# Graph neural network over 3,125 nodes and 53,125 edges

A Trainium2 kernel in raw Bass, and a series of changes to it. Each change is traced through the code, then its result is given.

Each layer aggregates one table row per edge into nodes in `edge_pass`, which walks 104 groups of 512 edges as 26 turns over a ring of four slots. The Pool engine copies edge indices into `idxs` and gathers table rows into `g`, the vector engine builds one-hot tiles `oh`, and the tensor engine multiplies the two into one PSUM bank of `ps` per slot. The vector engine then adds each bank into a window of `n.acc` whose start is loaded into a register from `n.base`. Counting semaphores order all of this: `got` for gathers, `hot` for builds, `used` for finished matmuls and `added` for finished adds. Every `Phase` ends in an all-engine barrier that clears its own semaphores, and then frees its buffers.

## The inputs

The reference program's inputs, by name, type and shape:

~~~text
x: float32 [3125, 128]
src: int32 [53125]
dst: int32 [53125]
edge_type_16: int32 [53125]
edge_type_4: int32 [53125]
edge_weight: float32 [53125]
edge_weight1: float32 [53125, 1]
L0_gnn_W_agg: float32 [128, 256]
L0_gnn_b_agg: float32 [128]
L0_gnn_gamma: float32 [128]
L0_gnn_beta: float32 [128]
L1_gnn_W1: float32 [2, 128, 128]
L1_gnn_root1: float32 [128, 128]
L1_gnn_b1: float32 [128]
L1_gnn_W2: float32 [2, 128, 128]
L1_gnn_root2: float32 [128, 128]
L1_gnn_b2: float32 [128]
L2_gnn_Wr1: float32 [4, 128, 64]
L2_gnn_br1: float32 [4, 64]
L2_gnn_Wr2: float32 [4, 64, 64]
L2_gnn_br2: float32 [4, 64]
L2_gnn_Wr3: float32 [4, 64, 128]
L2_gnn_br3: float32 [4, 128]
L2_gnn_Wn1: float32 [640, 64]
L2_gnn_bn1: float32 [64]
L2_gnn_Wn2: float32 [64, 64]
L2_gnn_bn2: float32 [64]
L2_gnn_Wn3: float32 [64, 128]
L2_gnn_bn3: float32 [128]
L3_gnn_W_rel: float32 [3, 16, 128, 128]
L3_gnn_b_rel: float32 [3, 128]
L3_gnn_W_loop: float32 [3, 128, 128]
L3_gnn_W_gat: float32 [3, 128, 128]
L3_gnn_attn_l: float32 [3, 4, 32]
L3_gnn_attn_r: float32 [3, 4, 32]
L3_gnn_b_gat: float32 [3, 128]
L3_gnn_W_fuse: float32 [256, 128]
L3_gnn_b_fuse: float32 [128]
L3_gnn_W_gate: float32 [129, 128]
L3_gnn_b_gate: float32 [128]
~~~

## The kernel

This version passes the check below. Parts that the changes do not touch are left out, as marked.

~~~python
from contextlib import ExitStack
import concourse.bass as bass
from concourse import mybir
P = 128
F32 = mybir.dt.float32
I32 = mybir.dt.int32
ALU = mybir.AluOpType
ACT = mybir.ActivationFunctionType
AX_X = mybir.AxisListType.X
N = 3125
D = 128
E = 53125
NT = 26
NP = NT * P
TPG = 4
GE = TPG * P
NG = -(-E // GE)
GR = P
TILES = GR * TPG
WIN = P
RING = 4
TURNS = NG // RING
R4, R16 = 4, 16
H, DH = 4, 32
HID = 64
LAYERS = 3
EPS = 1e-5
BIG = 1.0e30
PAD_NODE = 4000
FIRST_SEM = 110
FIRST_GATHER_SEM = 200
CH = [(4 * q, min(4, NT - 4 * q)) for q in range(-(-NT // 4))]
NCH = len(CH)
class Phase:
    def __init__(self, nc, name):
        self.nc, self.name, self.stack = nc, name, ExitStack()
        self.sems = []
    def __enter__(self):
        return self
    def sem(self, name):
        s = self.nc.alloc_semaphore(f"{self.name}_{name}", num=FIRST_SEM + len(self.sems))
        self.sems.append(s)
        return s
    def sb(self, name, shape, dt=F32):
        return self.stack.enter_context(self.nc.sbuf_tensor(f"{self.name}_{name}", shape, dt))
    def ps(self, name, shape, dt=F32):
        return self.stack.enter_context(self.nc.psum_tensor(f"{self.name}_{name}", shape, dt))
    def __exit__(self, *exc):
        if exc[0] is None:
            self.nc.all_engine_barrier(sems_to_clear=range(FIRST_SEM, FIRST_SEM + len(self.sems)))
            for s in self.sems:
                self.nc.release_semaphore(s)
        self.stack.close()
class Link:
    def __init__(self, eng, sem):
        self.eng, self.sem, self.n = eng, sem, 0
    def mark(self, ins):
        self.n += 1
        ins.then_inc(self.sem, 1)
    def join(self):
        self.eng.wait_ge(self.sem, self.n)
    def __call__(self, ins):
        self.mark(ins)
        self.join()
class Net:
    pass
def chunk(t, c):
    return t[:, c[0] * P:(c[0] + c[1]) * P]
def chunk3(t, c):
    return chunk(t, c).rearrange("p (t d) -> p t d", d=D)
def rows(dram, c):
    return dram[c[0] * P:(c[0] + c[1]) * P].rearrange("(t p) d -> p t d", p=P)
def load_phase(nc, n, a):
    with Phase(nc, "load") as ph:
        loaded, zeroed, built, made = ph.sem("loaded"), ph.sem("zeroed"), ph.sem("built"), ph.sem("made")
        turned = ph.sem("turned")
        iota_i = ph.sb("iota_i", [P, P], I32)
        wagg = ph.sb("wagg", [P, 2 * D])
        wt = ph.ps("wt", [P, 2, D])
        full, rest = NG - 1, E - (NG - 1) * GE
        xt, xr = N // P, N % P
        def col(v):
            return v.rearrange("(p o) -> p o", o=1)
        def bcast(v):
            return v.rearrange("(o d) -> o d", o=1).to_broadcast([P, D])
        plain = [
            (wagg[:, :], a["L0_gnn_W_agg"]),
            (n.w1[:, 0:2, :], a["L1_gnn_W1"].rearrange("k c o -> c k o")), (n.w1[:, 2, :], a["L1_gnn_root1"]),
            (n.w2[:, 0:2, :], a["L1_gnn_W2"].rearrange("k c o -> c k o")), (n.w2[:, 2, :], a["L1_gnn_root2"]),
            (n.wr1[:, :, :], a["L2_gnn_Wr1"].rearrange("r c o -> c r o")),
            (n.wr2[:, :, :], a["L2_gnn_Wr2"].rearrange("r c o -> c r o")),
            (n.wr3[:, :, :], a["L2_gnn_Wr3"].rearrange("r c o -> c r o")),
            (n.wn1[:, :, :], a["L2_gnn_Wn1"].rearrange("(k c) o -> c k o", c=D)),
            (n.wn2[:, :], a["L2_gnn_Wn2"]), (n.wn3[:, :], a["L2_gnn_Wn3"]),
# ... lines 95 to 129 left out
        with nc.allow_non_contiguous_dma(reason="bias vectors, one element per partition"), nc.Block() as block:
            @block.sync
            def _(sp):
                sp.wait_ge(zeroed, 4)
                for dst, src in after_zero:
                    sp.dma_start(dst, src).then_inc(loaded, 16)
                sp.wait_ge(loaded, 16 * (len(plain) + len(after_zero)))
            @block.scalar
            def _(act):
                for dst, src in plain:
                    act.dma_start(dst, src).then_inc(loaded, 16)
                act.wait_ge(turned, 1)
                nc.scalar.copy(n.wagg_t[:, :, :], wt[:, :, :]).then_inc(made, 1)
            @block.vector
            def _(dve):
                nc.vector.memset(n.x[:, :], 0.0).then_inc(zeroed, 1)
                nc.vector.memset(n.erow_i[:, :, :], 0).then_inc(zeroed, 1)
                dve.wait_ge(zeroed, 2)
                nc.vector.memset(n.erow_i[:, 1, :], PAD_NODE).then_inc(zeroed, 1)
                nc.vector.memset(n.erow_w[:, :, :], 0.0).then_inc(zeroed, 1)
                nc.vector.memset(n.ones[:, :], 1.0).then_inc(made, 1)
                nc.vector.memset(n.eps[:, :], EPS).then_inc(made, 1)
                dve.wait_ge(built, 2)
                nc.vector.tensor_copy(n.iota[:, :], iota_i[:, :]).then_inc(made, 1)
            @block.gpsimd
            def _(pool):
                nc.gpsimd.memset(n.ident[:, :], 0.0).then_inc(built, 1)
                nc.gpsimd.iota(iota_i[:, :], pattern=[[1, P]], base=0, channel_multiplier=0).then_inc(built, 1)
                pool.wait_ge(built, 2)
                nc.gpsimd.affine_select(out=n.ident[:, :], in_=n.ident[:, :], compare_op=ALU.not_equal, fill=1.0,
                                        base=0, pattern=[[-1, P]], channel_multiplier=1).then_inc(built, 1)
            @block.tensor
            def _(pe):
                pe.wait_ge(built, 3)
                pe.wait_ge(loaded, 16 * (len(plain) + len(after_zero)))
                for k in range(2):
                    t = nc.tensor.transpose(wt[:, k, :], wagg[:, k * D:(k + 1) * D], n.ident[:, :])
                t.then_inc(turned, 1)
def edge_phase(nc, n):
    with Phase(nc, "edge") as ph:
# ... lines 170 to 178 left out
        wsum = ph.sb("wsum", [P, 1])
        turn = ph.ps("turn", [P, 6, TPG, P])
        ends_t = ph.ps("ends_t", [P, 4, P])
        fields = [f[:, 0, :], idx4[:, :], idx16[:, :], dstc[:, :], dstl[:, :], n.erow_w[:, 1, :]]
        cols = [n.c_src, n.c_i4, n.c_i16, n.c_dst, n.c_dstl, n.c_u]
        with nc.Block() as block:
            @block.vector
            def _(dve):
# ... lines 187 to 205 left out
                for k, c in enumerate(cols):
                    dve.wait_ge(turned, k + 1)
                    v.tensor_copy(c[:, :].rearrange("p (g k) -> p k g", k=TPG), turn[:, k, :, :]).then_inc(taken, 1)
                dve.wait_ge(turned, 7)
                dve.wait_ge(ready, 1)
# ... lines 211 to 223 left out
            def _(pe):
                pe.wait_ge(ready, 1)
                for k, r in enumerate(fields):
                    for j in range(TPG):
                        t = nc.tensor.transpose(turn[:, k, j, :], r[:, j * P:(j + 1) * P], n.ident[:, :])
                    t.then_inc(turned, 1)
                nc.tensor.transpose(ends_t[0:H, 0, :], ends[:, 0, :], n.ident[:, :])
                nc.tensor.transpose(ends_t[0:H, 1, :], ends[:, 1, :], n.ident[:, :])
                nc.tensor.transpose(ends_t[0:H, 2, :], ends[:, 2, :], n.ident[:, :])
                nc.tensor.matmul(ends_t[:, 3, 0:1], n.ones[:, :], wsum[:, :], start=True, stop=True).then_inc(turned, 1)
# ... lines 234 to 248 left out
def norm_root(nc, act, sum_, root, var_ready, root_ready):
    act.wait_ge(var_ready, 1)
    nc.scalar.activation(root[:, 0, :], sum_[:, 3, :], ACT.Sqrt).then_inc(root_ready, 1)
def turn_and_store(nc, block, n, src, table, src_ready, turned, stored, ps):
    @block.tensor
    def _(pe):
        for q, c in enumerate(CH):
            pe.wait_ge(src_ready, q + 1)
            for j in range(c[1]):
                t = nc.tensor.transpose(ps[:, q, j, :], chunk(src, (c[0] + j, 1)), n.ident[:, :])
            t.then_inc(turned, 1)
    @block.sync
    def _(sp):
        for q, c in enumerate(CH):
            sp.wait_ge(src_ready, q + 1)
            sp.dma_start(rows(table, c), chunk3(src, c)).then_inc(stored, 16)
        sp.wait_ge(stored, 16 * NCH)
def norm_phase(nc, n, name, table):
    with Phase(nc, name) as ph:
        link_sem, var_ready, root_ready = ph.sem("link"), ph.sem("var"), ph.sem("root")
        h_ready, turned, stored = ph.sem("h_ready"), ph.sem("turned"), ph.sem("stored")
        sum_, root, sq = ph.sb("sum", [P, 4, NT]), ph.sb("rootv", [P, 2, NT]), ph.sb("sq", [P, 4, D])
        ps = ph.ps("ps", [P, NCH, 4, P])
        with nc.Block() as block:
            @block.vector
            def _(dve):
                link = Link(dve, link_sem)
                norm_steps(nc, ph, link, dve, n.x, n.hn, sum_, sq, root, var_ready, root_ready)
                for c in CH:
                    rstd = root[:, 1, c[0]:c[0] + c[1]].unsqueeze(2).to_broadcast([P, c[1], D])
                    nc.vector.scalar_tensor_tensor(out=chunk3(n.hn, c), in0=chunk3(n.hn, c), scalar=0.0, in1=rstd,
                                                   op0=ALU.max, op1=ALU.mult).then_inc(h_ready, 1)
            @block.scalar
            def _(act):
                norm_root(nc, act, sum_, root, var_ready, root_ready)
                for q, c in enumerate(CH):
                    act.wait_ge(turned, q + 1)
                    nc.scalar.copy(chunk3(n.ht, c), ps[:, q, 0:c[1], :])
            turn_and_store(nc, block, n, n.hn, table, h_ready, turned, stored, ps)
def edge_pass(nc, n, name, table, idx, width, mode):
    regions = {"degree": 2, "spline": 2, "plain": 1, "attend": 3}[mode]
    feats = min(width, D)
    with Phase(nc, name) as ph:
        idx_ready = [ph.sem(f"idx_ready{h}") for h in range(2)]
        got, got0 = n.got, n.got_count
        n.got_count += TURNS * 16 * TPG
        hot = [ph.sem(f"hot{s}") for s in range(RING)]
        used = [ph.sem(f"used{s}") for s in range(RING)]
        added = ph.sem("added")
        cleared, link_sem = ph.sem("cleared"), ph.sem("link")
        idxs = ph.sb("idxs", [P, 2, 2 * TPG], I32)
        g = ph.sb("g", [P, RING, TPG, width])
        oh = ph.sb("oh", [P, RING, TPG, WIN])
        ps = ph.ps("ps", [P, RING, 4 * P])
        if mode == "spline":
            ohw = ph.sb("ohw", [P, RING, TPG, 2, WIN])
        if mode == "attend":
            spread = [ph.sem(f"spread{s}") for s in range(RING)]
            scaled = [ph.sem(f"scaled{s}") for s in range(RING)]
            exs = ph.sb("exs", [P, RING, TPG, D])
            zs = ph.sb("zs", [P, RING, TPG, D])
            exg = n.ex[:, :].rearrange("p (t h) -> p t h", h=H)
        def build_ops():
            return 3 if mode == "spline" else 1
        with nc.Block() as block:
            @block.gpsimd
            def _(pool):
                with pool.Fori(1, TURNS + 1) as turn:
                    for s in range(RING):
                        half, j0 = s // 2, (s % 2) * TPG
                        if s % 2 == 0:
                            pool.wait_ge(got[s], turn * (16 * TPG) + (got0 - 16 * TPG))
                            pool.wait_ge(got[s + 1], turn * (16 * TPG) + (got0 - 16 * TPG))
                            pool.wait_ge(used[s], turn - 1)
                            nc.gpsimd.tensor_copy(idxs[:, half, :], idx[:, bass.ds(turn * (RING * TPG) + (s - RING) * TPG, 2 * TPG)]).then_inc(idx_ready[half], 1)
                        pool.wait_ge(cleared, 1)
                        if s % 2 == 0:
                            pool.wait_ge(idx_ready[half], turn)
                        else:
                            pool.wait_ge(used[s], turn - 1)
                        for j in range(TPG):
                            pool.indirect_dma_start(g[:, s, j, :], None, table, bass.IndirectOffsetOnAxis(
                                ap=idxs[:, half, j0 + j:j0 + j + 1], axis=0)).then_inc(got[s], 16)
            @block.tensor
            def _(pe):
                with pe.Fori(0, TURNS) as i:
                    for s in range(RING):
                        pe.wait_ge(got[s], i * (16 * TPG) + (got0 + 16 * TPG))
                        pe.wait_ge(hot[s], i * build_ops() + build_ops())
                        pe.wait_ge(added, i * RING + max(0, s + 1 - RING))
                        if mode == "attend":
                            pe.wait_ge(spread[s], i + 1)
                            pe.wait_ge(scaled[s], i + 1)
                        for j in range(TPG):
                            first, last = j == 0, j == TPG - 1
                            if mode == "spline":
                                mm = nc.tensor.matmul(ps[:, s, 0:2 * WIN], g[:, s, j, :], ohw[:, s, j, :, :].rearrange("p a w -> p (a w)"),
                                                      start=first, stop=last)
                                continue
                            left = [g[:, s, j, 0:feats]]
                            if mode == "degree":
                                left.append(n.ones[:, :])
                            if mode == "attend":
                                left += [zs[:, s, j, :], exs[:, s, j, :]]
                            for r, lt in enumerate(left):
                                mm = nc.tensor.matmul(ps[0:feats, s, r * WIN:(r + 1) * WIN], lt, oh[:, s, j, :],
                                                      start=first and r == 0, stop=last, skip_group_check=True)
                        mm.then_inc(used[s], 1)
            @block.vector
            def _(dve):
                v = nc.vector
                v.memset(n.acc[:, 0:regions, :], 0.0).then_inc(cleared, 1)
                dve.wait_ge(cleared, 1)
                iota = n.iota[:, :].unsqueeze(1).to_broadcast([P, TPG, WIN])
                with dve.Fori(0, TURNS) as i:
                    def build(s):
                        tiles = bass.ds(i * (RING * TPG) + s * TPG, TPG)
                        dstl = n.c_dstl[:, tiles].unsqueeze(2).to_broadcast([P, TPG, WIN])
                        dve.wait_ge(used[s], i)
                        v.tensor_tensor(oh[:, s, :, :], iota, dstl, ALU.is_equal).then_inc(hot[s], 1)
                        if mode == "spline":
                            u = n.c_u[:, tiles].unsqueeze(2).to_broadcast([P, TPG, WIN])
                            dve.wait_ge(hot[s], i * 3 + 1)
                            v.tensor_tensor(ohw[:, s, :, 1, :], oh[:, s, :, :], u, ALU.mult).then_inc(hot[s], 1)
                            dve.wait_ge(hot[s], i * 3 + 2)
                            v.tensor_tensor(ohw[:, s, :, 0, :], oh[:, s, :, :], ohw[:, s, :, 1, :], ALU.subtract).then_inc(hot[s], 1)
                        if mode == "attend":
                            dve.wait_ge(got[s], i * (16 * TPG) + (got0 + 16 * TPG))
                            dve.wait_ge(spread[s], i + 1)
                            v.tensor_tensor(zs[:, s, :, :], g[:, s, :, D:2 * D], exs[:, s, :, :], ALU.mult).then_inc(scaled[s], 1)
                    def add(s):
                        base = nc.vector.value_load(n.base[0:1, bass.ds(i * RING + s, 1)], min_val=0, max_val=NP - WIN)
                        dve.wait_ge(used[s], i + 1)
                        dve.wait_ge(added, i * RING + s)
                        out = n.acc[0:feats, 0:regions, bass.ds(base, WIN)]
                        v.tensor_tensor(out, out, ps[0:feats, s, 0:regions * WIN].rearrange("p (r w) -> p r w", w=WIN),
                                        ALU.add).then_inc(added, 1)
                    for s in range(RING):
                        build(s)
                        if s:
                            add(s - 1)
                    add(RING - 1)
            if mode == "attend":
                @block.scalar
                def _(act):
                    with act.Fori(0, TURNS) as i:
                        for s in range(RING):
                            act.wait_ge(used[s], i)
                            w = exg[:, bass.ds(i * (RING * TPG) + s * TPG, TPG), :]
                            nc.scalar.copy(exs[:, s, :, :].rearrange("p t (h d) -> p t h d", d=DH),
                                           w.unsqueeze(3).to_broadcast([P, TPG, H, DH])).then_inc(spread[s], 1)
def mean_layer(nc, n):
    with Phase(nc, "mean") as ph:
        link_sem, var_ready, root_ready = ph.sem("link"), ph.sem("var"), ph.sem("root")
        agg_ready, mixed = ph.sem("agg_ready"), ph.sem("mixed")
        sum_, root, sq = ph.sb("sum", [P, 4, NT]), ph.sb("rootv", [P, 2, NT]), ph.sb("sq", [P, 4, D])
        ps = ph.ps("ps", [P, NCH, 4, P])
        agg, y = n.acc[:, 0, :], n.acc[:, 1, :]
        with nc.Block() as block:
            @block.vector
            def _(dve):
                v = nc.vector
                link = Link(dve, link_sem)
                for c in CH:
                    link(v.tensor_scalar(chunk(n.rdeg, c), chunk(y, c), 1.0, None, ALU.max))
                    link(v.reciprocal(chunk(n.rdeg, c), chunk(n.rdeg, c)))
                    v.tensor_tensor(chunk(agg, c), chunk(agg, c), chunk(n.rdeg, c), ALU.mult).then_inc(agg_ready, 1)
                for q, c in enumerate(CH):
                    dve.wait_ge(mixed, q + 1)
                    b = n.rowb[:, 0, :].unsqueeze(1).to_broadcast([P, c[1], D])
                    link(v.tensor_tensor(chunk3(y, c), ps[:, q, 0:c[1], :], b, ALU.add))
                    link(v.tensor_tensor(chunk3(y, c), chunk3(y, c), chunk3(n.hn, c), ALU.add))
                norm_steps(nc, ph, link, dve, y, y, sum_, sq, root, var_ready, root_ready)
                for c in CH:
                    rstd = root[:, 1, c[0]:c[0] + c[1]].unsqueeze(2).to_broadcast([P, c[1], D])
                    gamma = n.rowb[:, 1, :].unsqueeze(1).to_broadcast([P, c[1], D])
                    beta = n.rowb[:, 2, :].unsqueeze(1).to_broadcast([P, c[1], D])
                    link(v.tensor_tensor(chunk3(y, c), chunk3(y, c), rstd, ALU.mult))
                    link(v.tensor_tensor(chunk3(y, c), chunk3(y, c), gamma, ALU.mult))
                    link(v.tensor_tensor(chunk3(y, c), chunk3(y, c), beta, ALU.add))
                    link(v.scalar_tensor_tensor(out=chunk3(n.x, c), in0=chunk3(y, c), scalar=0.0, in1=chunk3(n.x, c),
                                                op0=ALU.max, op1=ALU.add))
            @block.scalar
            def _(act):
                norm_root(nc, act, sum_, root, var_ready, root_ready)
            @block.tensor
            def _(pe):
                for q, c in enumerate(CH):
                    pe.wait_ge(agg_ready, q + 1)
                    for j in range(c[1]):
                        t = (c[0] + j, 1)
                        nc.tensor.matmul(ps[:, q, j, :], chunk(n.ht, t), n.wagg_t[:, 0, :], start=True, stop=False)
                        mm = nc.tensor.matmul(ps[:, q, j, :], chunk(agg, t), n.wagg_t[:, 1, :], start=False, stop=True)
                    mm.then_inc(mixed, 1)
def spline_layer(nc, n, name, w, bias_row, table):
    with Phase(nc, name) as ph:
        link_sem, agg_ready, mixed = ph.sem("link"), ph.sem("agg_ready"), ph.sem("mixed")
        out_ready, turned, stored = ph.sem("out_ready"), ph.sem("turned"), ph.sem("stored")
        ps = ph.ps("ps", [P, NCH, 4, P])
        a0, a1 = n.acc[:, 0, :], n.acc[:, 1, :]
        with nc.Block() as block:
            @block.vector
            def _(dve):
                v = nc.vector
                link = Link(dve, link_sem)
                for c in CH:
                    v.tensor_tensor(chunk(a0, c), chunk(a0, c), chunk(n.rdeg, c), ALU.mult).then_inc(agg_ready, 1)
                    v.tensor_tensor(chunk(a1, c), chunk(a1, c), chunk(n.rdeg, c), ALU.mult).then_inc(agg_ready, 1)
                for q, c in enumerate(CH):
                    dve.wait_ge(mixed, q + 1)
                    b = n.rowb[:, bias_row, :].unsqueeze(1).to_broadcast([P, c[1], D])
                    ins = v.tensor_tensor(chunk3(n.hn, c), ps[:, q, 0:c[1], :], b, ALU.add)
                    if table is not None:
                        ins.then_inc(out_ready, 1)
                        continue
                    link(ins)
                    link(v.tensor_tensor(chunk3(n.x, c), chunk3(n.x, c), chunk3(n.hn, c), ALU.add))
            @block.tensor
            def _(pe):
                for q, c in enumerate(CH):
                    pe.wait_ge(agg_ready, 2 * q + 2)
                    for j in range(c[1]):
                        t = (c[0] + j, 1)
                        nc.tensor.matmul(ps[:, q, j, :], chunk(a0, t), w[:, 0, :], start=True, stop=False)
                        nc.tensor.matmul(ps[:, q, j, :], chunk(a1, t), w[:, 1, :], start=False, stop=False)
                        mm = nc.tensor.matmul(ps[:, q, j, :], chunk(n.ht, t), w[:, 2, :], start=False, stop=True)
                    mm.then_inc(mixed, 1)
                if table is not None:
                    for q, c in enumerate(CH):
                        pe.wait_ge(out_ready, q + 1)
                        for j in range(c[1]):
                            t = nc.tensor.transpose(ps[:, q, j, :], chunk(n.hn, (c[0] + j, 1)), n.ident[:, :])
                        t.then_inc(turned, 1)
            if table is not None:
                @block.scalar
                def _(act):
                    for q, c in enumerate(CH):
                        act.wait_ge(turned, q + 1)
                        nc.scalar.copy(chunk3(n.ht, c), ps[:, q, 0:c[1], :])
                @block.sync
                def _(sp):
                    for q, c in enumerate(CH):
                        sp.wait_ge(out_ready, q + 1)
                        sp.dma_start(rows(table, c), chunk3(n.hn, c)).then_inc(stored, 16)
                    sp.wait_ge(stored, 16 * NCH)
# ... lines 494 to 527 left out
            def _(act):
                stages = ((a1, n.br1, HID, 0), (a2, n.br2, HID, R4), (a3, n.br3, P, 0))
                for q, c in enumerate(CH):
                    w = c[1] * P
                    for k, (out, bias, rows_, bank) in enumerate(stages):
                        for r in range(R4):
                            act.wait_ge(made[k], R4 * q + r + 1)
                            if q:
                                act.wait_ge(made[k + 1], R4 * (q - 1) + r + 1)
                            nc.scalar.activation(out[:, r, 0:w], ps[0:rows_, bank + r, 0:w], ACT.Relu,
                                                 bias=bias[:, r:r + 1]).then_inc(kept[k], 1)
            @block.vector
            def _(dve):
                for q, c in enumerate(CH):
                    for r in range(R4):
                        dve.wait_ge(made[3], R4 * q + r + 1)
                        nc.vector.tensor_copy(m[:, c[0]:c[0] + c[1], r, :],
                                              ps[:, R4 + r, 0:c[1] * HID].rearrange("p (t o) -> p t o", o=HID)).then_inc(kept[3], 1)
            @block.sync
            def _(sp):
                out = table.rearrange("(t p r) o -> p t (r o)", p=P, r=R4)
                for q, c in enumerate(CH):
                    sp.wait_ge(kept[3], R4 * (q + 1))
                    sp.dma_start(out[:, c[0]:c[0] + c[1], :], m[:, c[0]:c[0] + c[1], :, :].rearrange("p t r o -> p t (r o)")).then_inc(stored, 16)
                sp.wait_ge(stored, 16 * NCH)
# ... lines 553 to 585 left out
            def _(act):
                for q, c in enumerate(CH):
                    w = c[1] * P
                    act.wait_ge(summed, q + 1)
                    if q >= 2:
                        act.wait_ge(made[1], q - 1)
                    nc.scalar.activation(q1[:, q % 2, 0:w], t0[:, q % 2, 0:w], ACT.Relu, bias=n.bn12[:, 0:1]).then_inc(kept[0], 1)
                    act.wait_ge(made[1], q + 1)
                    if q >= 2:
                        act.wait_ge(made[2], q - 1)
                    nc.scalar.activation(q2[:, q % 2, 0:w], ps[0:HID, 1, q % 2, 0:w], ACT.Relu, bias=n.bn12[:, 1:2]).then_inc(kept[1], 1)
# ... lines 597 to 615 left out
def table_phase(nc, n, l, w_rel, table, elr_table):
    with Phase(nc, f"tab{l}") as ph:
# ... lines 618 to 631 left out
        with nc.Block() as block:
            @block.tensor
            def _(pe):
                pe.wait_ge(loaded, 16)
                for t in range(NT):
                    for half in range(2):
                        u = 2 * t + half
                        if u >= 3:
                            if (u - 3) % 2 == 0:
                                pe.wait_ge(took_a, (u - 3) // 2 + 1)
                            else:
                                pe.wait_ge(took_b, (u - 3) // 2 + 1)
                        for b in range(2):
# ... lines 645 to 652 left out
            def _(act):
                for t in range(NT):
                    act.wait_ge(made, 3 * t + 1)
                    if t >= 2:
                        act.wait_ge(stored_h[t % 2], 16 * (t // 2))
                    nc.scalar.copy(st[:, t % 2, 0:1024], ps[:, (2 * t) % 3, :]).then_inc(took_a, 1)
                    act.wait_ge(took_z, t + 1)
                    act.dma_start(tab[t, :, :, D:2 * D], zst[:, t % 2, :].unsqueeze(1).to_broadcast([P, R16, D])).then_inc(stored_z[t % 2], 16)
                for k in range(2):
                    act.wait_ge(stored_z[k], 16 * (NT // 2))
            @block.vector
            def _(dve):
                v = nc.vector
                link = Link(dve, link_sem)
                for t in range(NT):
                    dve.wait_ge(made, 3 * t + 2)
                    if t >= 2:
                        dve.wait_ge(stored_h[t % 2], 16 * (t // 2))
                    v.tensor_copy(st[:, t % 2, 1024:2048], ps[:, (2 * t + 1) % 3, :]).then_inc(took_b, 1)
                    dve.wait_ge(made, 3 * t + 3)
                    if t >= 2:
                        dve.wait_ge(stored_z[t % 2], 16 * (t // 2))
                    v.tensor_copy(zst[:, t % 2, :], psz[:, t % 2, 0:D]).then_inc(took_z, 1)
                    link(v.tensor_tensor(prod[:, :, :], psz[:, t % 2, 0:D].unsqueeze(1).to_broadcast([P, 2, D]), n.attn[:, l, :, :], ALU.mult))
                    v.reduce_sum(elr[:, t, :], prod[:, :, :].rearrange("p s (h d) -> p (s h) d", d=DH), AX_X).then_inc(scores, 1)
                    dve.wait_ge(scores, t + 1)
            @block.sync
            def _(sp):
                sp.dma_start(wrel[:, :, :], w_rel[l].rearrange("r c o -> c r o")).then_inc(loaded, 16)
                for t in range(NT):
                    sp.wait_ge(took_a, t + 1)
                    sp.wait_ge(took_b, t + 1)
                    sp.dma_start(tab[t, :, :, 0:D], st[:, t % 2, :].rearrange("p (r o) -> p r o", o=D)).then_inc(stored_h[t % 2], 16)
                sp.wait_ge(scores, NT)
                sp.dma_start(elr_table.rearrange("(t p) c -> p t c", p=P), elr[:, :, :]).then_inc(stored_e, 16)
                sp.wait_ge(stored_e, 16)
                for k in range(2):
                    sp.wait_ge(stored_h[k], 16 * (NT // 2))
def score_pass(nc, n, l, elr_table):
    HT = 8
    turns = NG * TPG // (2 * HT)
    with Phase(nc, f"sc{l}") as ph:
        src_ready = [ph.sem(f"src_ready{h}") for h in range(2)]
        dst_ready = [ph.sem(f"dst_ready{h}") for h in range(2)]
        started = ph.sem("started")
        got, got0 = n.score_got, n.score_count
        n.score_count += turns * 32 * HT
        used = [ph.sem(f"used{h}") for h in range(2)]
        cleared = ph.sem("cleared")
        idxs = ph.sb("idxs", [P, 2, 2, HT], I32)
        g = ph.sb("g", [P, 2, 2, HT, 2 * H])
        with nc.Block() as block:
            @block.gpsimd
            def _(pool):
                with pool.Fori(0, turns) as i:
                    for h in range(2):
                        tiles = bass.ds(i * (2 * HT) + h * HT, HT)
                        pool.wait_ge(used[h], i)
                        nc.gpsimd.tensor_copy(idxs[:, h, 0, :], n.c_src[:, tiles]).then_inc(src_ready[h], 1)
                        nc.gpsimd.tensor_copy(idxs[:, h, 1, :], n.c_dst[:, tiles]).then_inc(dst_ready[h], 1)
                        for side, ready in enumerate((src_ready[h], dst_ready[h])):
                            pool.wait_ge(ready, i + 1)
                            pool.sem_inc(started, 1)
                            for j in range(HT):
                                pool.indirect_dma_start(g[:, h, side, j, :], None, elr_table, bass.IndirectOffsetOnAxis(
                                    ap=idxs[:, h, side, j:j + 1], axis=0)).then_inc(got[h], 16)
            @block.vector
            def _(dve):
                nc.vector.memset(n.ex[:, :], 0.0).then_inc(cleared, 1)
                dve.wait_ge(cleared, 1)
                with dve.Fori(0, turns) as i:
                    for h in range(2):
                        dve.wait_ge(got[h], i * (32 * HT) + (got0 + 32 * HT))
                        out = n.ex[:, :].rearrange("p (t h) -> p t h", h=H)[:, bass.ds(i * (2 * HT) + h * HT, HT), :]
                        nc.vector.tensor_tensor(out, g[:, h, 0, :, 0:H], g[:, h, 1, :, H:2 * H], ALU.add).then_inc(used[h], 1)
def softmax_phase(nc, n, l):
    with Phase(nc, f"sm{l}") as ph:
        link_sem, leaky_ready, turned, cut = ph.sem("link"), ph.sem("leaky"), ph.sem("turned"), ph.sem("cut")
        ends_ready, ends_turned, carry_ready, carry_turned = ph.sem("ends"), ph.sem("ends_t"), ph.sem("carry"), ph.sem("carry_t")
        grown, back, spare = ph.sem("grown"), ph.sem("back"), ph.sem("spare")
        r = ph.sb("r", [P, H, GE])
        fwd = ph.sb("fwd", [P, GE])
        bwd = ph.sb("bwd", [P, GE])
        ends = ph.sb("ends_v", [P, 2, H])
        runs = ph.sb("runs", [H, 2, GR])
        carry = ph.sb("carry_v", [H, 2, GR])
        carried = ph.sb("carried", [P, 2, H])
        ps = ph.ps("ps", [P, H, TPG, P])
        pb = ph.ps("pb", [P, H, TPG, P])
        x = n.ex[:, :]
        xv = x.rearrange("p (g k h) -> p g k h", k=TPG, h=H)
        with nc.Block() as block:
            @block.vector
            def _(dve):
                v = nc.vector
                link = Link(dve, link_sem)
                v.scalar_tensor_tensor(out=x, in0=x, scalar=0.2, in1=x, op0=ALU.mult, op1=ALU.max).then_inc(leaky_ready, 1)
                def scans(h, first, last):
                    line = ps[:, h, :, :].rearrange("p k e -> p (k e)")
                    link(v.tensor_tensor_scan(fwd[:, :], n.rf[:, :], line, first, ALU.add, ALU.max))
                    link(v.tensor_tensor_scan(bwd[:, ::-1], n.rb[:, ::-1], fwd[:, ::-1], last, ALU.add, ALU.max))
                    return line
                for h in range(H):
                    dve.wait_ge(turned, h + 1)
                    scans(h, -BIG, -BIG)
                    link.mark(v.tensor_copy(ends[:, 0, h:h + 1], bwd[:, 0:1]))
                    link.mark(v.tensor_copy(ends[:, 1, h:h + 1], fwd[:, GE - 1:GE]))
                    link.join()
                v.memset(carry[:, :, :], -BIG).then_inc(ends_ready, 1)
                dve.wait_ge(ends_turned, 1)
                dve.wait_ge(ends_ready, 1)
                link.mark(v.tensor_tensor_scan(runs[:, 0, :], n.seg[:, 1, :], pb[0:H, 0, 1, :], -BIG, ALU.add, ALU.max))
                link.mark(v.tensor_tensor_scan(runs[:, 1, ::-1], n.seg[:, 2, ::-1], pb[0:H, 0, 0, ::-1], -BIG, ALU.add, ALU.max))
                link.join()
                link.mark(v.tensor_tensor(carry[:, 0, 1:GR], runs[:, 0, 0:GR - 1], n.seg[:, 0, 1:GR], ALU.add))
                link.mark(v.tensor_tensor(carry[:, 1, 0:GR - 1], runs[:, 1, 1:GR], n.seg[:, 0, 1:GR], ALU.add))
                link.join()
                v.tensor_copy(runs[:, :, :], carry[:, :, :]).then_inc(carry_ready, 1)
                dve.wait_ge(carry_turned, 1)
                link(v.tensor_copy(carried[:, :, :], pb[:, 1, 0:2, 0:H]))
                for h in range(H):
                    line = scans(h, carried[:, 0, h:h + 1], carried[:, 1, h:h + 1])
                    v.tensor_tensor(r[:, h, :], line, bwd[:, :], ALU.subtract).then_inc(cut, 1)
                    dve.wait_ge(cut, h + 1)
                for h in range(H):
                    dve.wait_ge(back, h + 1)
                    link.mark(v.tensor_copy(xv[:, :, :, h].rearrange("p g k -> p k g"), pb[:, h, :, :]))
            @block.tensor
            def _(pe):
                pe.wait_ge(leaky_ready, 1)
                for h in range(H):
                    for k in range(TPG):
                        t = nc.tensor.transpose(ps[:, h, k, :], xv[:, :, k, h], n.ident[:, :])
                    t.then_inc(turned, 1)
                pe.wait_ge(ends_ready, 1)
                nc.tensor.transpose(pb[0:H, 0, 0, :], ends[:, 0, :], n.ident[:, :])
                nc.tensor.transpose(pb[0:H, 0, 1, :], ends[:, 1, :], n.ident[:, :]).then_inc(ends_turned, 1)
                pe.wait_ge(carry_ready, 1)
                nc.tensor.transpose(pb[:, 1, 0, 0:H], runs[:, 0, :], n.ident[0:H, 0:H])
                nc.tensor.transpose(pb[:, 1, 1, 0:H], runs[:, 1, :], n.ident[0:H, 0:H]).then_inc(carry_turned, 1)
                for h in range(H):
                    pe.wait_ge(grown, h + 1)
                    for k in range(TPG):
                        t = nc.tensor.transpose(pb[:, h, k, :], r[:, h, k * P:(k + 1) * P], n.ident[:, :])
                    t.then_inc(back, 1)
            @block.scalar
            def _(act):
                for h in range(H):
                    act.wait_ge(cut, h + 1)
                    nc.scalar.activation(r[:, h, :], r[:, h, :], ACT.Exp).then_inc(grown, 1)
def fuse_phase(nc, n, l, out):
    with Phase(nc, f"fuse{l}") as ph:
# ... lines 805 to 814 left out
        with nc.Block() as block:
            @block.vector
            def _(dve):
# ... lines 818 to 821 left out
                for q, c in enumerate(CH):
                    w = c[1] * P
                    link(v.tensor_scalar(chunk(a2, c), chunk(a2, c), 1e-30, None, ALU.max))
                    link(v.reciprocal(chunk(a2, c), chunk(a2, c)))
                    link(v.tensor_tensor(chunk(a1, c), chunk(a1, c), chunk(a2, c), ALU.mult))
# ... lines 827 to 832 left out
                    if gating:
                        dve.wait_ge(sig, q + 1)
                        link(v.tensor_tensor(gate[:, q % 2, 0:w], gate[:, q % 2, 0:w], hc[:, q % 2, 0:w], ALU.mult))
                        v.tensor_scalar(chunk(n.ht, c), gate[:, q % 2, 0:w], 0.0, None, ALU.max).then_inc(h_ready, 1)
                    if last:
                        dve.wait_ge(turned, q + 1)
# ... lines 839 to 865 left out
            def _(act):
                act.wait_ge(bias_ready, 1)
                for q, c in enumerate(CH):
                    w = c[1] * P
                    act.wait_ge(fused, q + 1)
                    if not gating:
                        nc.scalar.activation(chunk(n.ht, c), ps[:, 1, q % 2, 0:w], ACT.Relu, bias=n.cols[:, 6:7]).then_inc(hc_ready, 1)
                        continue
                    if q >= 2:
                        act.wait_ge(h_ready, q - 1)
                    nc.scalar.activation(hc[:, q % 2, 0:w], ps[:, 1, q % 2, 0:w], ACT.Identity, bias=n.cols[:, 6:7]).then_inc(hc_ready, 1)
                    act.wait_ge(gated, q + 1)
                    nc.scalar.activation(gate[:, q % 2, 0:w], ps[:, 2, q % 2, 0:w], ACT.Sigmoid, bias=gbias[:, 0:1]).then_inc(sig, 1)
            if last:
                @block.sync
                def _(sp):
                    n_dma = 0
                    for q, c in enumerate(CH):
                        sp.wait_ge(x_ready, q + 1)
                        full = min(c[1], max(0, N // P - c[0]))
                        if full:
                            sp.dma_start(rows(out, (c[0], full)), chunk3(n.x, (c[0], full))).then_inc(stored, 16)
                            n_dma += 1
                        if c[0] <= N // P < c[0] + c[1]:
                            sp.dma_start(out[N // P * P:N, :], chunk(n.x, (N // P, 1))[0:N % P, :]).then_inc(stored, 16)
                            n_dma += 1
                    sp.wait_ge(stored, 16 * n_dma)
def kernel_body(nc, a, out):
    n = Net()
    h_table = nc.dram_tensor("h_table", (NP, D), F32).ap()
    m_table = nc.dram_tensor("m_table", (NP * R4, HID), F32).ap()
    g_table = nc.dram_tensor("g_table", (NP * R16, 2 * D), F32).ap()
    elr_table = nc.dram_tensor("elr_table", (NP, 2 * H), F32).ap()
    n.got = [nc.alloc_semaphore(f"got{s}", num=FIRST_GATHER_SEM + s) for s in range(RING)]
    n.score_got = [nc.alloc_semaphore(f"score_got{h}", num=FIRST_GATHER_SEM + RING + h) for h in range(2)]
    n.got_count = n.score_count = 0
    with ExitStack() as ctx:
        def sb(name, shape, dt=F32):
            return ctx.enter_context(nc.sbuf_tensor(name, shape, dt))
# ... lines 905 to 920 left out
        with ExitStack() as rows_ctx:
            n.erow_i = rows_ctx.enter_context(nc.sbuf_tensor("erow_i", [P, 4, GE], I32))
            n.erow_w = rows_ctx.enter_context(nc.sbuf_tensor("erow_w", [P, 2, GE], F32))
# ... lines 924 to 944 left out
_INS = ['x', 'src', 'dst', 'edge_type_16', 'edge_type_4', 'edge_weight', 'edge_weight1',
# ... lines 946 to 951 left out
def kernel(**inputs):
# ... lines 953 to 958 left out
    for name in _INS:
        v = _np.ascontiguousarray(inputs[name])
        arrays[f"in_{name}_dram"] = v
        args[name] = nc.dram_tensor(f"in_{name}_dram", v.shape, _mybir.dt.from_np(v.dtype), kind="ExternalInput").ap()
    out = nc.dram_tensor("out_0_dram", (N, D), F32, kind="ExternalOutput").ap()
# ... lines 964 to 967 left out
~~~

## The check

Each version is built for the chip and then run in the instruction-level simulator with its race detector on. The run must end, and the outputs must be finite and agree with the reference within bounds. A version can fail by a data race (a PSUM bank conflict among them), a semaphore race, a deadlock, NaN or inf, wrong values, a read of memory that it has not written, or a refusal by the build. The simulator fills memory that was never written with NaN and refuses most reads of bytes that still belong to an earlier tile.

## Change 1, to the kernel above

~~~diff
--- before.py
+++ after.py
@@ -317,25 +317,23 @@
                     for s in range(RING):
                         half, j0 = s // 2, (s % 2) * TPG
                         if s % 2 == 0:
-                            pool.wait_ge(got[s], turn * (16 * TPG) + (got0 - 16 * TPG))
-                            pool.wait_ge(got[s + 1], turn * (16 * TPG) + (got0 - 16 * TPG))
-                            pool.wait_ge(used[s], turn - 1)
+                            pool.wait_ge(used[s], turn)
+                            pool.wait_ge(used[s + 1], turn)
                             nc.gpsimd.tensor_copy(idxs[:, half, :], idx[:, bass.ds(turn * (RING * TPG) + (s - RING) * TPG, 2 * TPG)]).then_inc(idx_ready[half], 1)
-                        pool.wait_ge(cleared, 1)
-                        if s % 2 == 0:
+                            pool.wait_ge(cleared, 1)
                             pool.wait_ge(idx_ready[half], turn)
-                        else:
-                            pool.wait_ge(used[s], turn - 1)
                         for j in range(TPG):
                             pool.indirect_dma_start(g[:, s, j, :], None, table, bass.IndirectOffsetOnAxis(
                                 ap=idxs[:, half, j0 + j:j0 + j + 1], axis=0)).then_inc(got[s], 16)
             @block.tensor
             def _(pe):
+                for s in range(RING):
+                    pe.sem_inc(used[s], 1)
                 with pe.Fori(0, TURNS) as i:
                     for s in range(RING):
                         pe.wait_ge(got[s], i * (16 * TPG) + (got0 + 16 * TPG))
                         pe.wait_ge(hot[s], i * build_ops() + build_ops())
-                        pe.wait_ge(added, i * RING + max(0, s + 1 - RING))
+                        pe.wait_ge(added, i * RING + (s + 1))
                         if mode == "attend":
                             pe.wait_ge(spread[s], i + 1)
                             pe.wait_ge(scaled[s], i + 1)
@@ -359,12 +357,13 @@
                 v = nc.vector
                 v.memset(n.acc[:, 0:regions, :], 0.0).then_inc(cleared, 1)
                 dve.wait_ge(cleared, 1)
+                dve.sem_inc(added, RING)
                 iota = n.iota[:, :].unsqueeze(1).to_broadcast([P, TPG, WIN])
                 with dve.Fori(0, TURNS) as i:
                     def build(s):
                         tiles = bass.ds(i * (RING * TPG) + s * TPG, TPG)
                         dstl = n.c_dstl[:, tiles].unsqueeze(2).to_broadcast([P, TPG, WIN])
-                        dve.wait_ge(used[s], i)
+                        dve.wait_ge(used[s], i + 1)
                         v.tensor_tensor(oh[:, s, :, :], iota, dstl, ALU.is_equal).then_inc(hot[s], 1)
                         if mode == "spline":
                             u = n.c_u[:, tiles].unsqueeze(2).to_broadcast([P, TPG, WIN])
@@ -378,8 +377,8 @@
                             v.tensor_tensor(zs[:, s, :, :], g[:, s, :, D:2 * D], exs[:, s, :, :], ALU.mult).then_inc(scaled[s], 1)
                     def add(s):
                         base = nc.vector.value_load(n.base[0:1, bass.ds(i * RING + s, 1)], min_val=0, max_val=NP - WIN)
-                        dve.wait_ge(used[s], i + 1)
-                        dve.wait_ge(added, i * RING + s)
+                        dve.wait_ge(used[s], i + 2)
+                        dve.wait_ge(added, i * RING + (RING + s))
                         out = n.acc[0:feats, 0:regions, bass.ds(base, WIN)]
                         v.tensor_tensor(out, out, ps[0:feats, s, 0:regions * WIN].rearrange("p (r w) -> p r w", w=WIN),
                                         ALU.add).then_inc(added, 1)
@@ -393,7 +392,7 @@
                 def _(act):
                     with act.Fori(0, TURNS) as i:
                         for s in range(RING):
-                            act.wait_ge(used[s], i)
+                            act.wait_ge(used[s], i + 1)
                             w = exg[:, bass.ds(i * (RING * TPG) + s * TPG, TPG), :]
                             nc.scalar.copy(exs[:, s, :, :].rearrange("p t (h d) -> p t h d", d=DH),
                                            w.unsqueeze(3).to_broadcast([P, TPG, H, DH])).then_inc(spread[s], 1)
@@ -707,7 +706,7 @@
                 with pool.Fori(0, turns) as i:
                     for h in range(2):
                         tiles = bass.ds(i * (2 * HT) + h * HT, HT)
-                        pool.wait_ge(used[h], i)
+                        pool.wait_ge(used[h], i + 1)
                         nc.gpsimd.tensor_copy(idxs[:, h, 0, :], n.c_src[:, tiles]).then_inc(src_ready[h], 1)
                         nc.gpsimd.tensor_copy(idxs[:, h, 1, :], n.c_dst[:, tiles]).then_inc(dst_ready[h], 1)
                         for side, ready in enumerate((src_ready[h], dst_ready[h])):
@@ -720,6 +719,8 @@
             def _(dve):
                 nc.vector.memset(n.ex[:, :], 0.0).then_inc(cleared, 1)
                 dve.wait_ge(cleared, 1)
+                for h in range(2):
+                    dve.sem_inc(used[h], 1)
                 with dve.Fori(0, turns) as i:
                     for h in range(2):
                         dve.wait_ge(got[h], i * (32 * HT) + (got0 + 32 * HT))
~~~

Starting credits are put on `used[s]` and `added` in `edge_pass` and on `used[h]` in `score_pass`, their waits are re-based, and the gather loop's `got` waits become `used` waits. Two things are to be checked: whether each rewrite of `idxs` and `g` follows the previous turn's last read of them, and whether matmuls into `ps[:, s]` follow the previous turn's `add(s)`.

The tensor engine raises each `used[s]` once before its loop, and the last matmul of a slot raises it once per turn; the Trainium skill's TensorE page states that matmuls complete in program order. So `pool.wait_ge(used[s], turn)` and the same wait on `used[s + 1]` need the credit plus `turn - 1` finished turns. Those matmuls had waited for `got[s]`, 64 per turn from four gathers, and in mode "attend" for `scaled[s]`. The earlier gathers are therefore done with `idxs[:, half, :]`, and `g[:, s]` has been read, before the copy and both slots' gathers begin. In `score_pass`, `used[h]` at `i + 1` means the credit plus `i` sums, each behind its 256 counts of `got[h]`.

`added` starts at 4, and `add(s)` of turn i − 1 raises it to 4 + 4(i − 1) + s + 1, which is the threshold `i * RING + (s + 1)`. In turn 0 that threshold is at most 4, met by the credit. The waits inside `add(s)` move by the same credits, so each matmul group follows the add that emptied its bank.

Verdict: it passes the check.

Result: the version passed the check.

## Change 2, on top of change 1

~~~diff
--- before.py
+++ after.py
@@ -363,7 +363,7 @@
                     def build(s):
                         tiles = bass.ds(i * (RING * TPG) + s * TPG, TPG)
                         dstl = n.c_dstl[:, tiles].unsqueeze(2).to_broadcast([P, TPG, WIN])
-                        dve.wait_ge(used[s], i + 1)
+                        dve.wait_ge(used[s], i)
                         v.tensor_tensor(oh[:, s, :, :], iota, dstl, ALU.is_equal).then_inc(hot[s], 1)
                         if mode == "spline":
                             u = n.c_u[:, tiles].unsqueeze(2).to_broadcast([P, TPG, WIN])
~~~

The wait at the head of `build(s)` is lowered from `used[s]` at `i + 1` to `used[s]` at `i`, with the starting credit on `used[s]` kept. Two things are to be checked: whether every write of `oh[:, s]` follows the previous turn's matmuls that read it, and whether the previous turn's `add(s)`, with its own `used[s]` wait, precedes `build(s)` in the vector engine's stream.

`used[s]` holds a credit of 1 and gains one per finished turn of slot `s`. `build(s)` in turn i now asks for i, which the credit and i − 1 turns supply. By itself this line would let `oh[:, s]` be rewritten while the matmuls of turn i − 1 still read it. In turn 0 no matmul of the phase has read the slot, so there is nothing to protect.

`add(s)` waits with `dve.wait_ge(used[s], i + 2)`. In turn i − 1 that is i + 1: the credit plus i finished turns, which includes the matmuls in question. All four adds, ending with `add(RING - 1)`, stand in the loop body before the next trip of `dve.Fori`, so this wait precedes `build(s)` of turn i in the same stream. The Trainium skill's PSUM page gives the vector engine a strict FIFO queue, so the build cannot pass a wait in front of it.

Every write of `oh[:, s]`, and with it `ohw[:, s]` and `zs[:, s]`, follows the last read. The scalar engine's write of `exs[:, s]` keeps its own wait at `i + 1`.

Verdict: it passes the check.

Result: the version passed the check.

## Change 3, on top of change 1

~~~diff
--- before.py
+++ after.py
@@ -333,7 +333,7 @@
                     for s in range(RING):
                         pe.wait_ge(got[s], i * (16 * TPG) + (got0 + 16 * TPG))
                         pe.wait_ge(hot[s], i * build_ops() + build_ops())
-                        pe.wait_ge(added, i * RING + (s + 1))
+                        pe.wait_ge(added, i * RING + max(0, s + 1 - RING))
                         if mode == "attend":
                             pe.wait_ge(spread[s], i + 1)
                             pe.wait_ge(scaled[s], i + 1)
~~~

The tensor engine's wait on `added` is lowered from `i * RING + (s + 1)` to `i * RING + max(0, s + 1 - RING)`, with the starting credit of `RING` kept. Two things are to be checked: whether matmuls into `ps[:, s]` start only after the previous turn's `add(s)` has finished reading it, and whether reaching the `hot[s]` threshold implies that this `add(s)` has completed.

For s from 0 to 3, `max(0, s + 1 - RING)` is 0, so the tensor engine waits for `added` at 4i. The counter holds a credit of 4, so 4i needs only 4(i − 1) adds, those through turn i − 2. This wait does not cover `add(s)` of turn i − 1, and the order of reads and matmuls on `ps[:, s]` must come from the line above it. In turn 0 no add has read the bank yet.

That line waits for `hot[s]` at `i * build_ops() + build_ops()`, the finished `build(s)` of turn i. Each turn of the vector stream is build(0), build(1), add(0), build(2), add(1), build(3), add(2), add(3), and each add waits for `added` at `i * RING + (RING + s)`, the credit plus all earlier adds.

For s = 0, 1, 2, `add(s + 1)` of turn i − 1 waits for `add(s)` to complete and stands before `build(s)` of turn i. For s = 3, `add(0)` of turn i waits for 4i + 4, which includes the previous `add(3)`, and stands before `build(3)`. Reaching the `hot[s]` threshold therefore proves that the bank has been read.

Verdict: it passes the check.

Result: the version passed the check.

## Change 4, to the kernel above

~~~diff
--- before.py
+++ after.py
@@ -359,6 +359,7 @@
                 v = nc.vector
                 v.memset(n.acc[:, 0:regions, :], 0.0).then_inc(cleared, 1)
                 dve.wait_ge(cleared, 1)
+                dve.sem_inc(added, RING)
                 iota = n.iota[:, :].unsqueeze(1).to_broadcast([P, TPG, WIN])
                 with dve.Fori(0, TURNS) as i:
                     def build(s):
~~~

The vector engine now raises `added` by `RING` before its loop in `edge_pass`, and the waits on `added` keep their thresholds. Two things are to be checked: whether the tensor engine overwrites `ps[:, s]` only after the previous turn's `add(s)` has read it, and whether each `add(s)` reads its window of `n.acc` only after the preceding add's write has completed.

Each `ps[:, s]` is one bank of 512 fp32 values and is first reused in turn 1. The tensor engine's wait on `added` asks for 4i, and four of these are now credit, so it vouches only for adds through turn i − 2. What remains is `hot[s]`, raised by a build queued behind the previous add. In turn 0 no slot has an earlier add, so this place cannot break there.

`add(s)` waits with `dve.wait_ge(added, i * RING + s)`, which should count the adds before it. In turn 0 `add(1)` needs 1 and finds at least 4, so it passes with `add(0)` unfinished. Its wait on `used[1]` reaches back through `hot[1]` to `build(1)`, which precedes `add(0)`. Both adds read and write `n.acc` at register bases limited only to 0 through 3200.

`add(1)` thus reads `n.acc` unordered after the write of `add(0)`, a data race. On a chip `build(2)` lies between them, and the Trainium skill's VectorE page says one intervening op removed the measured stale reads; `add(2)` and `add(3)` have no build between them.

Verdict: it fails with a data race.

Result: the version failed with a data race.

~~~text
RaceCondition: Single-core race (core 0)
READ(acc) without proper synchronization with prior op WRITE(acc) which is DVE instruction #80, but this READ is only synchronized with DVE instructions through #79.
Prior Instruction I-632 : DVE TensorTensor out=[dt.float32@acc_set:R[DVE_tmp_635][[9984, 128], [3328, 2], [1, 128]]] in=[dt.float32@acc_set:R[DVE_tmp_635][[9984, 128], [3328, 2], [1, 128]], dt.float32@pass0_ps_set:[[2048, 128], [1, 256]]] op=AluOpType.add  update:S[pass0_added]++1
Current Instruction I-662 : DVE TensorTensor out=[dt.float32@acc_set:R[DVE_tmp_665][[9984, 128], [3328, 2], [1, 128]]] in=[dt.float32@acc_set:R[DVE_tmp_665][[9984, 128], [3328, 2], [1, 128]], dt.float32@pass0_ps_set+512:[[2048, 128], [1, 256]]] op=AluOpType.add  update:S[pass0_added]++1
  Fil
~~~
